# A change to a kernel

A Trainium2 kernel in raw Bass. Each change is traced through the code before it is run; then its result is given, and at the end why.

## The inputs

From the reference program:

~~~python
kernel_name = 'mk_gnn_preln_d1_gnn_r32_8099e9'
~~~

The reference program's inputs, by name, type and shape:

~~~text
x: float32 [50000, 128]
src: int32 [50000]
dst: int32 [50000]
edge_attr_128: float32 [50000, 128]
edge_type_8: int32 [50000]
L0_gnn_weight: float32 [2, 8, 128, 128]
L0_gnn_root: float32 [2, 128, 128]
L0_gnn_bias: float32 [2, 128]
L0_gnn_bn_gamma: float32 [2, 128]
L0_gnn_bn_beta: float32 [2, 128]
~~~

## The kernel

This version passes the check below. Parts that the changes do not touch are left out, as marked.

~~~python
import math
import concourse.bass as bass
from concourse import mybir
from contextlib import ExitStack
P = 128
FP32 = mybir.dt.float32
I32 = mybir.dt.int32
U32 = mybir.dt.uint32
BF16 = mybir.dt.bfloat16
ALU = mybir.AluOpType
ACT = mybir.ActivationFunctionType
BN_EPS = 1e-5
LN_EPS = 1e-5
def wait(eng, sem, value):
    if value > 0:
        eng.wait_ge(sem, value)
class Chain:
    def __init__(self, eng, sem):
        self.eng, self.sem, self.count = eng, sem, 0
    def mark(self, instruction):
        instruction.then_inc(self.sem, 1)
        self.count += 1
    def join(self):
        self.eng.wait_ge(self.sem, self.count)
    def link(self, instruction):
        self.mark(instruction)
        self.join()
def gnn_kernel(nc, x, src, dst, edge_attr, edge_type, weight, root, bias, gamma, beta, out):
    N, D = x.shape
    E = src.shape[0]
    L, R = weight.shape[0], weight.shape[1]
    assert D == P and edge_attr.shape == (E, D) and L == 2
    CW = 8
    F = -(-N // (P * CW)) * CW
    FE = F
    NC = F // CW
    PV = N - (P - 1) * F
    assert E == N and 0 < PV < F and PV % CW == 0
    FULL = PV // CW
    NROWS = P * (F + 2)
    PADDST = P * (F + 1)
    KEYS = (R + 1) * NROWS
    BIG = float(1 << 22)
    SPARE_ROW = P * F
    T = P - 1
    H = 4
    W4 = H * D
    NT = -(-E // T)
    NTP = -(-NT // P) * P
    NB = NTP // P
    NG = -(-NT // H)
    FULLB = NT // P
    assert NB == FULLB + 1 and T * (P * FULLB) + T < E
    REST = NT - FULLB * P
    ENDW = E - (T * (NT - 1) - 1)
    HB, XB, SM, OB = 27, 4, 3, 4
    LEAD, LAST_LEAD = (27, 9), 7
    SLOTS = 4
    AHEAD = 2
    RING = (HB, 10)
    HELD = [6 * i + 6 for i in range(8)]
    OWN_FIRST = [3 * i + 2 for i in range(11)]
    ZW = 14 * D
    ZN = F * D // ZW
    CZ = -(-((KEYS + P) // P) // ZW)
    KEPT = 38
    EARLY = [c for c in range(NC) if c % 2 == 1]
    NE = 2 * len(EARLY)
    ES = 4
    ROWS = [[c for c in range(NC) if c not in (HELD, OWN_FIRST)[l]] for l in range(2)]
    NR = [len(ROWS[l]) for l in range(2)]
    def own_half(g):
        k = (g - 6) // 4
        return k if g >= 6 and (g - 6) % 4 == 0 and k < 2 * len(OWN_FIRST) else None
    assert 6 + 4 * 2 * len(OWN_FIRST) <= NG
    def early_half(g):
        k = g // 2 - 1
        return k if g % 2 == 1 and 0 <= k < NE else None
    assert 2 * (NE - 1) + 3 < NG - 1
    ARENA = KEPT * CW * D
    def tiles(g):
        return [s * NG + g for s in range(H) if s * NG + g < NT]
    ORDER = [(g, t) for g in range(NG) for t in tiles(g)]
    assert sorted(t for g, t in ORDER) == list(range(NT)) and tiles(0) == [s * NG for s in range(H)]
    def sums_done(l, g):
        return l * NT + sum(len(tiles(k)) for k in range(g + 1))
    ctx = ExitStack()
    with ctx:
        def sb(name, shape, dt=FP32):
            return ctx.enter_context(nc.sbuf_tensor(name, shape, dt))
        def sem(name):
            return ctx.enter_context(nc.semaphore(name))
        def dram(name, shape):
            return nc.dram_tensor(name, shape, FP32, kind="Internal").ap()
# ... lines 95 to 100 left out
        arena = sb("arena", [P, ARENA])
        chunk_mem = sb("chunk_mem", [P, 2 * SLOTS * CW * D])
        used = {"arena": 0, "chunk": 0}
        def part(which, mem, shape, dt=FP32):
            n = math.prod(shape[1:])
            flat = mem[:, used[which]:used[which] + n]
            used[which] += n
            if dt != FP32:
                flat = flat.bitcast(dt)
            if len(shape) == 3:
                flat = flat.rearrange("p (a b) -> p a b", a=shape[1])
            if len(shape) == 4:
                flat = flat.rearrange("p (a b c) -> p a b c", a=shape[1], b=shape[2])
            return flat
        def early(shape, dt=FP32):
            return part("arena", arena, shape, dt)
        def setup(shape, dt=FP32):
            return part("chunk", chunk_mem, shape, dt)
# ... lines 119 to 122 left out
        w_sb = [early([P, R * D]) for l in range(L)]
# ... lines 124 to 130 left out
        J = H - 1
# ... lines 132 to 158 left out
        places_i = setup([P, P], I32)
        same_key = setup([P, D])
        junk = setup([P, D])
        near_i = sb("near_i", [P, 2], I32)
        tails = sb("tails", [P, 2, R])
        through = sb("through", [P, 2])
        carry_in = sb("carry_in", [P, 2, R])
        row_in = setup([P, 4, P])[0:R]
        row_carry = setup([P, 2, P + 1])[0:R]
        mk_mem = early([P, 2 * R * W4])
        used["mk"] = 0
        def before_mk(shape, dt=FP32):
            return part("mk", mk_mem, shape, dt)
        tm_src = before_mk([P, NB, P + 1], I32)
        tm_dst = before_mk([P, NB, P + 1], I32)
        tm_type = before_mk([P, NB, P + 1], I32)
        tm_inv = before_mk([P, NB, P])
        srcf = before_mk([P, NB, P])
        dstf = before_mk([P, NB, P + 1])
        slot = before_mk([P, NB, P])
        agree = before_mk([P, NB, P])
        back = before_mk([P, P])
        keep = before_mk([P, NB, P])
        kill = before_mk([P, NB, P])
        spare_i = before_mk([P, NB, P], I32)
        spare_row = before_mk([P, NB, P])
        src_t = early([P, NTP], U32)
        idx_t = early([P, NTP], U32)
        dst_t = early([P, NTP])
        ikey_t = early([P, NTP])
        inv_t = early([P, NTP])
        xb = early([P, XB, H, D])
        mt = early([P, 3, W4])
        rows_b = early([P, NB * P // 2])[:, :].bitcast(BF16).rearrange("p (b e) -> p b e", b=NB)
        iota_f = early([P, P])
        iota_i = setup([P, P], I32)
        ident_b = early([P, P // 2])[:, :].bitcast(BF16)
        mk = mk_mem.rearrange("p (s r n) -> p s r n", s=2, r=R)
        flags_from = used["arena"]
        sm = early([P, SM, W4])
        yb = early([P, 2, H, D])
        ob = early([P, OB, H, D])
        hb_from = used["arena"]
        hb = early([P, HB, H, D])
        assert flags_from + R * FE <= used["arena"]
        is_type = arena[:, flags_from:flags_from + R * FE].rearrange("p (r e) -> p r e", r=R)
        both = [mk_mem[:, a * NB * (P + 1):a * NB * (P + 1) + FE] for a in range(3)]
        both += [mk_mem[:, 3 * NB * (P + 1) + NB * P + a * (NB * P + 4):][:, 0:FE] for a in range(R - 3)]
        st6 = sb("st6", [P, CW, 6])
        mv = sb("mv", [P, CW, 2])
        ve = sb("ve", [P, CW])
        sd = sb("sd", [P, CW])
        rstd = sb("rstd", [P, 2, CW])
        nmr = sb("nmr", [P, 2, CW])
        xc = chunk_mem[:, 0:SLOTS * CW * D].rearrange("p (s c d) -> p s c d", s=SLOTS, d=D)
        ac = chunk_mem[:, SLOTS * CW * D:2 * SLOTS * CW * D].rearrange("p (s c d) -> p s c d", s=SLOTS, d=D)
        ht = sb("ht", [P, 2, CW * D])
        spare = sb("spare", [P, 2, CW * D])
        eh = spare[:, :, :].rearrange("p a (b c d) -> p (a b) c d", b=2, d=D)
        bstat = sb("bstat", [P, NC * 2, 6])
        bmv = sb("bmv", [P, 2])
        bsd = sb("bsd", [P, 1])
        bsq = sb("bsq", [P, 1])
        brs = sb("brs", [P, 1])
        mean_b = sb("mean_b", [P, 1])
        dev_b = sb("dev_b", [P, 1])
        kept = arena[:, 0:KEPT * CW * D].rearrange("p (k n) -> p k n", k=KEPT)
        assert used["arena"] <= ARENA and used["chunk"] <= 2 * SLOTS * CW * D, used
        assert hb_from + RING[1] * W4 <= (KEPT - 10) * CW * D and len(OWN_FIRST) <= 12
        def own_at(i):
            if i < 10:
                return kept[:, KEPT - 10 + i, :]
            return spare[:, i - 10, :]
        assert all(c < KEPT - 10 + i for i, c in enumerate(OWN_FIRST[:10])) and all(c < KEPT for c in OWN_FIRST)
        HELD_SLOTS = [k for k in range(NG - HB, NG) if k % HB % 2 == 0 and k % HB + 1 < HB][:len(HELD)]
        assert len(HELD_SLOTS) == len(HELD)
        def place(l, c):
            return ROWS[l].index(c) % SLOTS
        def rows_at(l, c):
            if l == 0 and c in HELD:
                k = HELD_SLOTS[HELD.index(c)] % HB
                return hb[:, k:k + 2, :, :].rearrange("p s c d -> p (s c) d")
            return xc[:, place(l, c), :, :]
        SPILLED = NC - KEPT - 2 - 2 - SLOTS
        assert SPILLED > 0 and SPILLED + 2 <= KEPT
        def flat_chunk(mem, s):
            return mem[:, s, :, :].rearrange("p c d -> p (c d)")
        def sums_at(c):
            k = c - KEPT
            if k < 0:
                return kept[:, c, :]
            if k < SPILLED + 2:
                return spare[:, k % 2, :]
            if c < NC - SLOTS:
                return flat_chunk(xc, place(1, c + 2))
            return flat_chunk(ac, c % SLOTS)
        def spilled(c):
            return 0 <= c - KEPT < SPILLED
        def sums_last(c):
            return kept[:, c - KEPT, :] if spilled(c) else sums_at(c)
        def x_last(c):
            s = c % SLOTS
            if s < 2:
                return xc[:, place(1, NC - 2 + s), :, :]
            return ht[:, s - 2, :].rearrange("p (c d) -> p c d", d=D)
        def pb(name):
            return ctx.enter_context(nc.psum_tensor(name, [P, W4], FP32))
        ps_t = [pb("ps_t0"), pb("ps_t1")]
        ps_y = [pb("ps_y0"), pb("ps_y1")]
        ps_o = [pb("ps_o0"), pb("ps_o1")]
        ps_s = [pb("ps_s0"), pb("ps_s1")]
        ps_turn, ps_type = ps_t[0], ps_s
# ... lines 271 to 304 left out
        tminv_in = sem("tminv_in")
        inv_ps = sem("inv_ps")
# ... lines 307 to 315 left out
        m_ready = sem("m_ready")
# ... lines 317 to 319 left out
        y_ps = sem("y_ps")
# ... lines 321 to 366 left out
        def row_dma(eng, tile, a, c, semaphore, load):
            n = P if c < FULL else P - 1
            far = bass.AP(a.tensor, c * CW * D, [[F * D, n], [1, CW * D]]).rearrange("p (c d) -> p c d", d=D)
            for lo, hi in ((0, 112), (112, n)):
                o, i = (tile[lo:hi], far[lo:hi]) if load else (far[lo:hi], tile[lo:hi])
                eng.dma_start(o, i).then_inc(semaphore, 16)
        def table_dma(eng, tile, a, c, semaphore, load):
            far = bass.AP(a.tensor, c * CW * D, [[F * D, P], [1, CW * D]])
            near = tile.rearrange("p c d -> p (c d)")
            o, i = (near, far) if load else (far, near)
            eng.dma_start(o, i).then_inc(semaphore, 16)
        def half_rows(k):
            c = EARLY[k // 2]
            return c * CW + (k % 2) * H, P if c < FULL else P - 1
        def rows_of(g):
            return len(tiles(g)) if early_half(g) is None else 2 * H
        def late_chunks(c):
            return sum(1 for k in range(c) if k not in EARLY)
        def rows_count(l, c):
            before = ROWS[0] if l == 1 else ROWS[0][:ROWS[0].index(c) + 1]
            n = sum(16 if k in EARLY else 32 for k in before if place(0, k) == place(l, c))
            return n if l == 0 else n + 16 * (ROWS[1].index(c) // SLOTS + 1)
        def turned_count(l, c):
            if l == 0:
                return c + 1
            return NC + sum(1 for k in ROWS[1] if k <= c)
        def slot_uses(gg, ring):
            return gg // ring + 1
        def hb_slot(gg):
            return gg % NG % RING[gg // NG]
        def got_count(gg):
            return 16 * sum(len(tiles(k % NG)) for k in range(gg + 1) if hb_slot(k) == hb_slot(gg))
        def tiles_done(gg, ring):
            return sum(len(tiles(k % NG)) for k in range(gg % ring, gg + 1, ring))
        def chunk_uses(c):
            return c // SLOTS + 1
        def xb_parts(g):
            ts = tiles(g)
            w = len(ts)
            if g == 0:
                return [(1, 113, 0, 1, 0), (113, P, 0, 1, 112), (0, P, 1, w - 1, T * ts[1] - 1)]
            if ts[-1] == NT - 1:
                return [(0, P, 0, w - 1, T * g - 1), (0, ENDW, w - 1, 1, T * (NT - 1) - 1)]
            return [(0, P, 0, w, T * g - 1)]
        def xb_count(gg):
            return 16 * sum(len(xb_parts(k % NG)) for k in range(gg % XB, gg + 1, XB))
        @block.sync
        def _(sp):
            def tile_rows(near, far, landed):
                sp.dma_start(near[:, 1:FULLB, :],
                             bass.AP(far.tensor, T * P - 1, [[T, P], [T * P, FULLB - 1], [1, P + 1]])).then_inc(landed, 16)
                for a, b in ((1, 113), (113, P)):
                    sp.dma_start(near[a:b, 0, :], bass.AP(far.tensor, T * a - 1, [[T, b - a], [1, P + 1]])).then_inc(landed, 16)
                sp.dma_start(near[0:1, 0, 1:P + 1], bass.AP(far.tensor, 0, [[P, 1], [1, P]])).then_inc(landed, 16)
                sp.dma_start(near[0:REST - 1, FULLB, :],
                             bass.AP(far.tensor, T * P * FULLB - 1, [[T, REST - 1], [1, P + 1]])).then_inc(landed, 16)
                sp.dma_start(near[REST - 1:REST, FULLB, 0:ENDW],
                             bass.AP(far.tensor, T * (NT - 1) - 1, [[P, 1], [1, ENDW]])).then_inc(landed, 16)
# ... lines 425 to 436 left out
            def edge_rows(g, l):
                gg = l * NG + g
                wait(sp, t_ready, gg - XB + 1)
                for lo, hi, j, w, e in xb_parts(g):
                    far = bass.AP(edge_attr.tensor, e * D, [[D, hi - lo], [T * NG * D, w], [1, D]])
                    sp.dma_start(xb[lo:hi, gg % XB, j:j + w, :], far).then_inc(xb_in[gg % XB], 16)
# ... lines 443 to 450 left out
            def half_out(k):
                sp.wait_ge(eh_ready, k + 1)
                sp.dma_start(bass.AP(hn_tab.tensor, half_rows(k)[0] * D, [[F * D, P], [1, H * D]]),
                             eh[:, k % ES, :, :].rearrange("p c d -> p (c d)")).then_inc(eh_out[k % ES], 16)
# ... lines 455 to 484 left out
                def node_rows(k):
                    c = ROWS[l][k]
                    s = place(l, c)
                    if k >= SLOTS:
                        sp.wait_ge(hT_ps, turned_count(l, ROWS[l][k - SLOTS]))
                    elif l == 1:
                        sp.wait_ge(hT_ps, NC)
                    if l == 0 and c not in EARLY:
                        row_dma(sp, xc[:, s, :, :], x, c, xc_in[s], True)
                    else:
                        table_dma(sp, xc[:, s, :, :], (hn_tab, h1_tab)[l], c, xc_in[s], True)
# ... lines 496 to 532 left out
        def _(pool):
# ... lines 534 to 545 left out
            def at(ap):
                return bass.IndirectOffsetOnAxis(ap=ap, axis=0)
            def gather(g, t, l):
                gg = l * NG + g
                if t == g:
                    if g >= RING[l]:
                        pool.wait_ge(tr_ps, gg - RING[l] + 1)
                pool.indirect_dma_start(out=hb[:, hb_slot(gg), t // NG, :], out_offset=None, in_=(x, h1_tab)[l],
                                        in_offset=at(src_t[:, t:t + 1])).then_inc(got[hb_slot(gg)], 16)
            def scatter(g, t, l, add):
                gg = l * NG + g
                if t == g:
                    pool.wait_ge(ob_ready, gg + 1)
                how = {"compute_op": ALU.add, "bounds_check": N - 1, "oob_is_err": False} if add else {}
                pool.indirect_dma_start(out=acc[l], out_offset=at(idx_t[:, t:t + 1]), in_=ob[:, gg % OB, t // NG, :],
                                        in_offset=None, **how).then_inc(scat_out[gg % OB], 16)
            def scatter_alone(g, t, l):
                gg = l * NG + g
                j = t // NG
                if j > 0:
                    pool.wait_ge(scat_out[gg % OB], 16 * (tiles_done(gg, OB) - len(tiles(g)) + j))
                elif gg > 0:
                    pool.wait_ge(scat_out[(gg - 1) % OB], 16 * tiles_done(gg - 1, OB))
                scatter(g, t, l, True)
            def gathers_before(n, l):
                first, least = LEAD[l] * H, LAST_LEAD * H
                return min(NT, first + n * (NT - first) // (NT - least))
            def join_streams(l):
                for s in range(OB):
                    last = max(k for k in range((l + 1) * NG) if k % OB == s)
                    pool.wait_ge(scat_out[s], 16 * tiles_done(last, OB))
                pool.wait_ge(join_at_ready, 1)
                pool.wait_ge(join_ready, l + 1)
                pool.indirect_dma_start(out=acc[l], out_offset=at(join_at[:, 0:1]), in_=join_sum[:, :], in_offset=None,
                                        bounds_check=N - 1, oob_is_err=False, compute_op=ALU.add).then_inc(joined, 16)
            pool.wait_ge(src_ready, 1)
            for g, t in ORDER[:gathers_before(0, 0)]:
# ... lines 583 to 602 left out
            with pool.If(unsorted > 0):
                pool.wait_ge(cidx_ready, 1)
                pool.wait_ge(counts_zero, 16 * CZ)
                for j in range(FE):
                    wait(pool, counted, 16 * j)
                    pool.indirect_dma_start(out=key_count, out_offset=at(add_i[:, j:j + 1]), in_=in_tile[:, j:j + 1],
                                            in_offset=None, compute_op=ALU.add).then_inc(counted, 16)
# ... lines 610 to 617 left out
        def _(dve):
# ... lines 619 to 628 left out
            v.memset(xb[:, 0:2, :, :], 0.0)
            v.memset(tm_inv[:, :, :], 0.0).then_inc(blank, 1)
            v.memset(zcol[:, :], 0.0)
            own.link(v.memset(ones[:, :], 1.0))
# ... lines 633 to 638 left out
            dve.wait_ge(cols_ps, 1)
            v.tensor_copy(src_t[:, :], ps_t[0][:, :]).then_inc(src_ready, 1)
            dve.wait_ge(tm_in, 16 * 12)
            own.link(v.tensor_copy(dstf[:, :, :], tm_dst[:, :, :]))
# ... lines 643 to 688 left out
            def scan(to, same, add, initial, way):
                return v.tensor_tensor_scan(to[:, way], same[:, way], add[:, way], initial, ALU.mult, ALU.add)
# ... lines 691 to 738 left out
                def over_equal(col, weights, how, val, n):
                    dve.wait_ge(keyb_ps, n + 1)
                    slow.link(v.tensor_scalar(same_key[:, :], ps_t[n % 2][:, 0:D], col, None, ALU.is_equal))
                    dve.sem_inc(keyb_read, 1)
                    slow.link(v.tensor_tensor_reduce(out=junk[:, :], in0=same_key[:, :], in1=weights[:, :], scale=1.0, scalar=0.0,
                                                     op0=ALU.mult, op1=how, accum_out=val))
# ... lines 745 to 757 left out
                slow.link(v.tensor_scalar(idx_t[:, :], firsts, BIG, None, ALU.add))
                slow.link(v.tensor_scalar(ikey_t[:, :], ikey_t[:, :], -1.0, float(P), ALU.mult, ALU.add))
                slow.link(v.memset(ikey_t[0:1, :], -1.0))
                slow.link(v.memset(join_row[:, :], BIG))
                dve.wait_ge(cnt_got, 16 * FE)
            dve.sem_inc(idx_ready, 1)
            dve.sem_inc(meta_ready, 1)
            own.link(v.tensor_scalar(total[:, :], total[:, :], 1.0, None, ALU.max))
            v.reciprocal(inv[:, :], total[:, :]).then_inc(inv_ready, 1)
            dve.wait_ge(inv_ps, 1)
            own.link(v.tensor_copy(inv_t[:, :], ps_y[0][:, :]))
            own.link(v.memset(inv_t[0:1, :], 1.0))
            dve.wait_ge(params_in, 16 * 5 * L)
            for l in range(L):
                ws = w_sb[l][:, 0:(R - 1) * D].rearrange("p (r o) -> p r o", o=D)
                ins = v.tensor_tensor(ws, ws, w_sb[l][:, (R - 1) * D:R * D].unsqueeze(1).to_broadcast([P, R - 1, D]), ALU.subtract)
            ins.then_inc(w_ready, 1)
            def flat(ap):
                return ap.rearrange("p c d -> p (c d)")
            def group_stats(g):
                dve.wait_ge(got[hb_slot(g)], got_count(g))
# ... lines 779 to 792 left out
            def group_scales(g):
                w = rows_of(g)
                wait(dve, h_ready, g - 1)
                dve.wait_ge(sd_ready, g + 1)
                own.link(v.reciprocal(rstd[:, g % 2, 0:w], sd[:, 0:w]))
                v.scalar_tensor_tensor(nmr[:, g % 2, 0:w], mv[:, 0:w, 0], -1.0, rstd[:, g % 2, 0:w],
                                       ALU.mult, ALU.mult).then_inc(rs_ready, 1)
            def edge_sum(g, l):
                gg = l * NG + g
                w = len(tiles(g))
                h4 = hb[:, hb_slot(gg), 0:w, :]
                x4 = xb[:, gg % XB, 0:w, :]
                if l == 0:
                    dve.wait_ge(h_ready, g + 1)
                    dve.wait_ge(xb_in[gg % XB], xb_count(gg))
                    v.tensor_tensor(flat(h4), flat(h4), flat(x4), ALU.add).then_inc(t_ready, 1)
                else:
                    dve.wait_ge(got[hb_slot(gg)], got_count(gg))
                    own.link(v.tensor_tensor(h4, h4, bn_b[:, 0, :].unsqueeze(1).to_broadcast([P, w, D]), ALU.mult))
                    own.link(v.tensor_tensor(h4, h4, bn_b[:, 1, :].unsqueeze(1).to_broadcast([P, w, D]), ALU.add))
                    dve.wait_ge(xb_in[gg % XB], xb_count(gg))
                    v.scalar_tensor_tensor(flat(h4), flat(h4), 0.0, flat(x4), ALU.max, ALU.add).then_inc(t_ready, 1)
            def by_type(g, l):
                gg = l * NG + g
                n = len(tiles(g)) * D
                dve.wait_ge(types_ps, gg + 1)
                dve.wait_ge(m_ready, gg + 1)
                wait(dve, y_ps, gg - 1)
                for r in range(R - 1):
                    ins = v.scalar_tensor_tensor(mk[:, gg % 2, r, 0:n], ps_type[gg % 2][:, 0:n], float(r), mt[:, gg % 3, 0:n],
                                                 ALU.is_equal, ALU.mult)
                ins.then_inc(mk_ready, 1)
            def same_node(g, l):
                gg = l * NG + g
                if gg >= SM:
                    k = gg - SM
                    dve.wait_ge(o_ps, sums_done(k // NG, k % NG))
                for t in tiles(g):
                    c = slice(t // NG * D, (t // NG + 1) * D)
                    ins = v.tensor_scalar(sm[:, gg % SM, c], iota_f[:, :], ikey_t[:, t:t + 1], inv_t[:, t:t + 1],
                                          ALU.is_equal, ALU.mult)
                ins.then_inc(s_ready, 1)
            def join_plan():
                own.link(v.tensor_tensor(join_same[:, :], join_row[:, 0:J - 1], join_row[:, 1:J], ALU.is_equal))
                own.mark(v.scalar_tensor_tensor(join_to[:, 0:J - 1], join_same[:, :], BIG, join_row[:, 0:J - 1], ALU.mult, ALU.add))
                own.mark(v.tensor_copy(join_to[:, J - 1:J], join_row[:, J - 1:J]))
                mix = join_mix[:, :, :].rearrange("p a b -> p (a b)")
                own.link(v.memset(mix, 0.0))
                own.mark(v.memset(mix[:, 0:J * J:J + 1], 1.0))
                own.mark(v.tensor_copy(mix[:, 1:J * J:J + 1], join_same[:, :]))
                own.link(v.tensor_tensor(mix[:, J - 1:J], join_same[:, 0:1], join_same[:, 1:2], ALU.mult))
                dve.sem_inc(join_set, 1)
            def join_rows():
                dve.wait_ge(join_to_ps, 1)
                v.tensor_copy(join_at[:, :], ps_t[1][0:J, 0:1]).then_inc(join_at_ready, 1)
            for l in range(L):
                for i in range(-3, NG):
# ... lines 850 to 852 left out
                        join_rows()
                    if l == 0 and i + 3 < NG:
                        group_stats(i + 3)
                    if i >= 0:
                        by_type(i, l)
                    if l == 0 and i + 3 < NG:
                        group_scales(i + 3)
                    if 0 <= i + 2 < NG:
                        edge_sum(i + 2, l)
                    if i >= 0:
                        same_node(i, l)
                def row_stats(c):
                    if c in HELD:
                        dve.wait_ge(held_in, 32 * len(HELD))
                    else:
                        dve.wait_ge(xc_in[place(0, c)], rows_count(0, c))
                    for j in range(CW):
                        own.mark(v.bn_stats(st6[:, j, :], rows_at(0, c)[:, j, :]))
                    own.join()
                    for j in range(CW):
                        own.mark(v.bn_aggr(mv[:, j, :], st6[:, j, :]))
                    own.join()
                    v.tensor_scalar(ve[:, :], mv[:, :, 1], LN_EPS, None, ALU.add).then_inc(nve_ready, 1)
                def row_scales(c):
                    u = late_chunks(c)
                    wait(dve, nh_ready, u - 1)
                    dve.wait_ge(nsd_ready, u + 1)
                    own.link(v.reciprocal(rstd[:, u % 2, :], sd[:, :]))
                    v.scalar_tensor_tensor(nmr[:, u % 2, :], mv[:, :, 0], -1.0, rstd[:, u % 2, :], ALU.mult, ALU.mult).then_inc(nrs_ready, 1)
                def add_own(c, l=l):
# ... lines 883 to 885 left out
                    for q in range(2):
                        rows = flat(ac[:, s, q * H:q * H + H, :])
                        if l == 1 and c in OWN_FIRST:
                            i = OWN_FIRST.index(c)
                            dve.wait_ge(first_ready, 2 * i + q + 1)
                            v.tensor_tensor(rows, rows, own_at(i)[:, q * W4:(q + 1) * W4], ALU.add).then_inc(sum_ready, 1)
                        else:
                            dve.wait_ge(own_ps, 2 * (turned_count(l, c) - 1) + q + 1)
                            v.tensor_tensor(rows, rows, ps_o[q][:, :], ALU.add).then_inc(sum_ready, 1)
                def features(c):
                    n = P if c < FULL else P - 1
                    for q in range(2):
                        if l == 0:
                            dve.wait_ge(sT_ps, c + 1)
                            rows = ps_s[q][:, :]
                        else:
                            dve.wait_ge(keep_ready, 2 * c + q + 1)
                            rows = sums_at(c)[:, q * W4:(q + 1) * W4]
                        ins = v.bn_stats(bstat[:, 2 * c + q, :], rows.rearrange("p (w d) -> p w d", d=D)[:, :, 0:n])
                        ins.then_inc(stat_read, 1)
                for c in range(NC + 4):
                    if l == 0 and c < NC and c not in EARLY:
# ... lines 908 to 929 left out
            for c in range(NC):
                s = c % SLOTS
                dve.wait_ge(x_in[s], 32 * chunk_uses(c))
                for q in range(2):
                    dve.wait_ge(fT_ps, 2 * c + q + 1)
                    rows = flat(x_last(c)[:, q * H:q * H + H, :])
                    v.tensor_tensor(rows, rows, ps_t[q][:, :], ALU.add).then_inc(f_ready, 1)
        @block.scalar
        def _(act):
# ... lines 939 to 958 left out
            def root_of(g):
                w = rows_of(g)
                act.wait_ge(ve_ready, g + 1)
                a_.activation(sd[:, 0:w], ve[:, 0:w], ACT.Sqrt).then_inc(sd_ready, 1)
            def normalised(g):
                act.wait_ge(rs_ready, g + 1)
                k = early_half(g)
                if k is not None:
                    for j in range(H):
                        row = eh[:, k % ES, j, :]
                        ins = a_.activation(row, row, ACT.Relu, scale=rstd[:, g % 2, H + j:H + j + 1],
                                            bias=nmr[:, g % 2, H + j:H + j + 1])
                    ins.then_inc(eh_ready, 1)
                for j in range(len(tiles(g))):
                    row = hb[:, hb_slot(g), j, :]
                    ins = a_.activation(row, row, ACT.Relu, scale=rstd[:, g % 2, j:j + 1], bias=nmr[:, g % 2, j:j + 1])
                ins.then_inc(h_ready, 1)
            def message(g, l):
                gg = l * NG + g
                n = len(tiles(g)) * D
                act.wait_ge(tr_ps, gg + 1)
                wait(act, y_ps, gg - 2)
                a_.activation(mt[:, gg % 3, 0:n], ps_turn[:, 0:n], ACT.Relu).then_inc(m_ready, 1)
            def products_out(g, l):
                gg = l * NG + g
                w = len(tiles(g))
                act.wait_ge(y_ps, gg + 1)
                if gg >= 2:
                    act.wait_ge(o_ps, sums_done((gg - 2) // NG, (gg - 2) % NG))
                a_.activation(yb[:, gg % 2, 0:w, :].rearrange("p w d -> p (w d)"), ps_y[gg % 2][:, 0:w * D],
                              ACT.Copy).then_inc(yb_ready, 1)
            def carry(g, l):
                gg = l * NG + g
                w = len(tiles(g))
                act.wait_ge(yb_ready, gg + 1)
                to = yb[0:1, gg % 2, 0:w, :].rearrange("p w d -> p (w d)")
                if g == 0:
                    a_.activation(to, zeros[0:1, 0:w * D], ACT.Copy).then_inc(carried, 1)
                else:
                    act.wait_ge(o_ps, sums_done(l, g - 1))
                    a_.activation(to, ps_o[(gg - 1) % 2][0:1, 0:w * D], ACT.Copy).then_inc(carried, 1)
            def sums_out(g, l):
                gg = l * NG + g
                w = len(tiles(g))
                act.wait_ge(o_ps, sums_done(l, g))
                if gg >= OB:
                    act.wait_ge(scat_out[gg % OB], 16 * tiles_done(gg - OB, OB))
                a_.activation(ob[:, gg % OB, 0:w, :].rearrange("p w d -> p (w d)"), ps_o[gg % 2][:, 0:w * D],
                              ACT.Copy).then_inc(ob_ready, 1)
            def first_turned(k):
                act.wait_ge(ownT_ps, k + 1)
                if k >= 2:
                    act.wait_ge(first_ps, k - 1)
                a_.activation(ht[:, k % 2, 0:W4], ps_t[1][:, :], ACT.Relu, scale=bn_col[:, 0, 0:1],
                              bias=bn_col[:, 0, 1:2]).then_inc(ownT_ready, 1)
            def first_out(k):
                act.wait_ge(first_ps, k + 1)
                a_.activation(own_at(k // 2)[:, k % 2 * W4:(k % 2 + 1) * W4], ps_t[1][:, :], ACT.Copy).then_inc(first_ready, 1)
            for l in range(L):
                for i in range(-3, NG + 2):
# ... lines 1019 to 1034 left out
                act.wait_ge(join_ps, l + 1)
                wait(act, joined, 16 * l)
                a_.activation(join_sum[:, :], ps_y[0][0:J, 0:D], ACT.Copy).then_inc(join_ready, 1)
                def own_rows(c, l=l):
                    u = turned_count(l, c) - 1
                    for q in range(2):
                        act.wait_ge(hT_ps, u + 1)
                        wait(act, own_ps, 2 * (u - 2) + q + 1)
                        part_ = ht[:, u % 2, q * W4:(q + 1) * W4]
                        if l == 0:
                            ins = a_.activation(part_, ps_t[q][:, :], ACT.Copy)
                        else:
                            ins = a_.activation(part_, ps_t[q][:, :], ACT.Relu, scale=bn_col[:, 0, 0:1], bias=bn_col[:, 0, 1:2])
                        ins.then_inc(hT_ready, 1)
                def rows_scaled(c):
                    u = late_chunks(c)
                    act.wait_ge(nrs_ready, u + 1)
                    for j in range(CW):
                        row = rows_at(0, c)[:, j, :]
                        ins = a_.activation(row, row, ACT.Relu, scale=rstd[:, u % 2, j:j + 1], bias=nmr[:, u % 2, j:j + 1])
                    ins.then_inc(nh_ready, 1)
                def store_sums(c):
                    s = c % SLOTS
                    act.wait_ge(sum_ready, 2 * c + 2)
                    table_dma(act, ac[:, s, :, :], h1_tab, c, h1_out[s], False)
                def keep_sums(c):
                    for q in range(2):
                        act.wait_ge(sT_ps, NC + c + 1)
                        k = c - KEPT
                        if 2 <= k < SPILLED + 2:
                            act.wait_ge(spill_out[k % 2], 16 * (k // 2))
                            act.wait_ge(stat_read, 2 * NC + 2 * (c - 2) + q + 1)
                        a_.activation(sums_at(c)[:, q * W4:(q + 1) * W4], ps_s[q][:, :], ACT.Copy).then_inc(keep_ready, 1)
                    if spilled(c):
                        act.wait_ge(keep_ready, 2 * c + 2)
                        act.dma_start(spill[:, k * CW * D:(k + 1) * CW * D], sums_at(c)).then_inc(spill_out[k % 2], 16)
                for c in range(NC + 3):
                    if l == 0:
                        if c < NC and c not in EARLY:
                            act.wait_ge(nve_ready, late_chunks(c) + 1)
                            a_.activation(sd[:, :], ve[:, :], ACT.Sqrt).then_inc(nsd_ready, 1)
                        if 0 <= c - 1 < NC:
                            own_rows(c - 1)
# ... lines 1078 to 1086 left out
                act.wait_ge(bn_var, l + 1)
                a_.activation(bsq[:, :], bsd[:, :], ACT.Sqrt).then_inc(bn_sd, 1)
            act.wait_ge(bn_ready, 2)
            for c in range(NC + 1):
                if c < NC:
                    if spilled(c):
                        act.wait_ge(spill_in[(c - KEPT) % 2], 16 * ((c - KEPT) // 2 + 1))
                    sums = sums_last(c)
                    for q in range(2):
                        part_ = sums[:, q * W4:(q + 1) * W4]
                        a_.activation(part_, part_, ACT.Identity, scale=bn_col[:, 1, 0:1], bias=bn_col[:, 1, 1:2]).then_inc(aff_ready, 1)
                if c >= 1:
                    s = (c - 1) % SLOTS
# ... lines 1100 to 1102 left out
        def _(pe):
            te = nc.tensor
            def on_all(to, col):
                return te.matmul(to, col.to_broadcast([P, P]), ident[:, :], start=True, stop=True)
            def cols(bank, of):
                for b in range(NB):
                    last = te.transpose(bank[:, b * P:(b + 1) * P], of[:, b, 0:P], ident[:, :])
                return last
            pe.wait_ge(consts, 6)
            pe.wait_ge(cols_ready, 1)
            cols(ps_t[0], srcf).then_inc(cols_ps, 1)
            pe.wait_ge(cols_ready, 2)
            cols(ps_t[1], dstf).then_inc(cols_ps, 1)
            pe.wait_ge(falls_ready, 1)
            te.matmul(ps_s[0][:, 0:1], ones[:, :], falls[:, :], start=True, stop=True).then_inc(flag_ps, 1)
            pe.wait_ge(cols_ready, 3)
            cols(ps_o[0], slot)
            cols(ps_y[0], kill)
            cols(ps_o[1], agree).then_inc(cols_ps, 1)
            pe.wait_ge(tails_ready, 1)
            for w in range(2):
# ... lines 1124 to 1135 left out
            pe.wait_ge(flag_ready, 1)
            unsorted = pe.value_load(flag_i[0:1, 0:1], min_val=0, max_val=1)
            with pe.If(unsorted > 0):
                pe.wait_ge(keys_ready, 1)
                for n in range(FE + NTP):
                    wait(pe, keyb_read, n - 1)
                    col = key[:, n:n + 1] if n < FE else dst_t[:, n - FE:n - FE + 1]
                    on_all(ps_t[n % 2][:, 0:D], col).then_inc(keyb_ps, 1)
                pe.wait_ge(keyb_read, FE + NTP)
            pe.wait_ge(tminv_in, 32)
            cols(ps_y[0], tm_inv).then_inc(inv_ps, 1)
            pe.wait_ge(params_in, 16 * 5 * L)
            pe.wait_ge(meta_ready, 1)
            pe.wait_ge(w_ready, 1)
            def turn(g, l):
                gg = l * NG + g
                pe.wait_ge(t_ready, gg + 1)
                wait(pe, m_ready, gg)
                for j in range(len(tiles(g))):
                    last = te.transpose(ps_turn[:, j * D:(j + 1) * D], hb[:, hb_slot(gg), j, :], ident[:, :])
                last.then_inc(tr_ps, 1)
            def spread(bank, g):
                for t in tiles(g):
                    j = t // NG
                    last = te.matmul(bank[:, j * D:(j + 1) * D], ident_b[:, t % P:t % P + 1].to_broadcast([P, P]),
                                     rows_b[:, t // P, :], start=True, stop=True)
                return last
            def types(g, l):
                gg = l * NG + g
                wait(pe, mk_ready, gg - 1)
                spread(ps_type[gg % 2], g).then_inc(types_ps, 1)
            def products(g, j, l):
                gg = l * NG + g
                if j >= len(tiles(g)):
                    return
                c = slice(j * D, (j + 1) * D)
                if j == 0:
                    pe.wait_ge(mk_ready, gg + 1)
                    wait(pe, yb_ready, gg - 1)
                for r in range(R - 1):
                    te.matmul(ps_y[gg % 2][:, c], mk[:, gg % 2, r, c], w_sb[l][:, r * D:(r + 1) * D], start=r == 0, stop=False)
                last = te.matmul(ps_y[gg % 2][:, c], mt[:, gg % 3, c], w_sb[l][:, (R - 1) * D:R * D], start=False, stop=True)
                if j == len(tiles(g)) - 1:
                    last.then_inc(y_ps, 1)
            def node_sums(g, l):
                gg = l * NG + g
                pe.wait_ge(s_ready, gg + 1)
                pe.wait_ge(carried, gg + 1)
                wait(pe, ob_ready, gg - 1)
                for j in range(len(tiles(g))):
                    c = slice(j * D, (j + 1) * D)
                    te.matmul(ps_o[gg % 2][:, c], sm[:, gg % SM, c], yb[:, gg % 2, j, :], start=True, stop=True).then_inc(o_ps, 1)
            def first_rows(k):
                i = k // 2
                pe.wait_ge(own_in[i % 2], 16 * (i // 2 + 1))
                wait(pe, first_ready, k)
                for j in range(H):
                    a = (k % 2 * H + j) * D
                    last = te.transpose(ps_t[1][:, j * D:(j + 1) * D], own_at(i)[:, a:a + D], ident[:, :])
                last.then_inc(ownT_ps, 1)
            def first_product(k):
                pe.wait_ge(ownT_ready, k + 1)
                for j in range(H):
                    last = te.matmul(ps_t[1][:, j * D:(j + 1) * D], ht[:, k % 2, j * D:(j + 1) * D], root_sb[:, D:2 * D],
                                     start=True, stop=True)
                last.then_inc(first_ps, 1)
            for l in range(L):
                for i in range(-2, NG + 1):
                    for j in range(H):
                        if l == 1 and j == 2 and own_half(i) is not None:
                            first_rows(own_half(i))
                        if l == 1 and j == 2 and i >= 2 and own_half(i - 2) is not None:
                            first_product(own_half(i - 2))
                        if 0 <= i < NG:
                            products(i, j, l)
                        if j == 1 and 0 <= i + 2 < NG:
                            types(i + 2, l)
                            turn(i + 2, l)
                    if i >= 1:
                        node_sums(i - 1, l)
                    if l == 0 and i == 10:
                        pe.wait_ge(join_set, 1)
                        te.matmul(ps_t[1][0:J, 0:1], join_to[:, :], ones[0:1, 0:1], start=True, stop=True).then_inc(join_to_ps, 1)
                pe.wait_ge(ob_ready, (l + 1) * NG)
                for s in range(J):
# ... lines 1221 to 1223 left out
                def rows_turned(c, l=l):
                    if l == 0 and c not in EARLY:
                        pe.wait_ge(nh_ready, late_chunks(c) + 1)
                    else:
                        pe.wait_ge(xc_in[place(l, c)], rows_count(l, c))
                    wait(pe, hT_ready, 2 * (turned_count(l, c) - 1))
                    for j in range(CW):
                        last = te.transpose(ps_t[j // H][:, (j % H) * D:(j % H + 1) * D], rows_at(l, c)[:, j, :], ident[:, :])
                    last.then_inc(hT_ps, 1)
                def own_product(c, l=l):
                    u = turned_count(l, c) - 1
                    for q in range(2):
                        pe.wait_ge(hT_ready, 2 * u + q + 1)
                        before = [k for k in ROWS[1] if k < c] if l == 1 else list(range(c))
                        if before or l == 1:
                            pe.wait_ge(sum_ready, 2 * (l * NC + (before[-1] if before else -1)) + q + 1)
                        for j in range(H):
                            k = (q * H + j) * D
                            last = te.matmul(ps_o[q][:, j * D:(j + 1) * D], ht[:, u % 2, k:k + D], root_sb[:, l * D:(l + 1) * D],
                                             start=True, stop=True)
                        last.then_inc(own_ps, 1)
                def sums_turned(c, l=l):
                    cc = l * NC + c
                    s = c % SLOTS
                    pe.wait_ge(sum_ready, 2 * cc + 2)
                    if l == 0:
                        wait(pe, stat_read, 2 * c)
                    else:
                        pe.wait_ge(stat_read, 2 * NC)
                        wait(pe, keep_ready, 2 * c)
                    for j in range(CW):
                        last = te.transpose(ps_s[j // H][:, (j % H) * D:(j % H + 1) * D], ac[:, s, j, :], ident[:, :])
                    last.then_inc(sT_ps, 1)
# ... lines 1257 to 1271 left out
            for c in range(NC):
                sums = sums_last(c)
                for q in range(2):
                    pe.wait_ge(aff_ready, 2 * c + q + 1)
                    wait(pe, f_ready, 2 * (c - 1) + q + 1)
                    for j in range(H):
                        a = (q * H + j) * D
                        last = te.transpose(ps_t[q][:, j * D:(j + 1) * D], sums[:, a:a + D], ident[:, :])
                    last.then_inc(fT_ps, 1)
_INS = ['x', 'src', 'dst', 'edge_attr_128', 'edge_type_8', 'L0_gnn_weight', 'L0_gnn_root', 'L0_gnn_bias',
        'L0_gnn_bn_gamma', 'L0_gnn_bn_beta']
def kernel(**inputs):
# ... lines 1284 to 1289 left out
    for name in _INS:
        a = _np.ascontiguousarray(inputs[name])
        arrays[f"in_{name}_dram"] = a
        args.append(nc.dram_tensor(f"in_{name}_dram", a.shape, _mybir.dt.from_np(a.dtype), kind="ExternalInput").ap())
    out = nc.dram_tensor("out_0_dram", inputs["x"].shape, _mybir.dt.float32, kind="ExternalOutput").ap()
# ... lines 1295 to 1298 left out
~~~

## The check

Each version is built for the chip and then run in the instruction-level simulator with its race detector on. The run must end, and the outputs must be finite and agree with the reference within bounds. A version can fail by a data race, a semaphore race, a deadlock, NaN or inf, wrong values, a read of memory that it has not written, or a refusal by the build. The simulator fills memory that was never written with NaN and refuses most reads of bytes that still belong to an earlier tile.

## Change 1, to the kernel above

~~~diff
--- before.py
+++ after.py
@@ -53,13 +53,13 @@
     assert NB == FULLB + 1 and T * (P * FULLB) + T < E
     REST = NT - FULLB * P
     ENDW = E - (T * (NT - 1) - 1)
-    HB, XB, SM, OB = 27, 4, 3, 4
-    LEAD, LAST_LEAD = (27, 9), 7
+    HB, XB, SM, OB = 20, 4, 3, 4
+    LEAD, LAST_LEAD = (20, 9), 7
     SLOTS = 4
     AHEAD = 2
-    RING = (HB, 10)
+    RING = (HB, 9)
     HELD = [6 * i + 6 for i in range(8)]
-    OWN_FIRST = [3 * i + 2 for i in range(11)]
+    OWN_FIRST = [3 * i + 2 for i in range(9)]
     ZW = 14 * D
     ZN = F * D // ZW
     CZ = -(-((KEYS + P) // P) // ZW)
@@ -165,7 +165,8 @@
         carry_in = sb("carry_in", [P, 2, R])
         row_in = setup([P, 4, P])[0:R]
         row_carry = setup([P, 2, P + 1])[0:R]
-        mk_mem = early([P, 2 * R * W4])
+        MK = 3
+        mk_mem = early([P, MK * (R - 1) * W4])
         used["mk"] = 0
         def before_mk(shape, dt=FP32):
             return part("mk", mk_mem, shape, dt)
@@ -188,12 +189,13 @@
         ikey_t = early([P, NTP])
         inv_t = early([P, NTP])
         xb = early([P, XB, H, D])
-        mt = early([P, 3, W4])
+        MT = 4
+        mt = early([P, MT, W4])
         rows_b = early([P, NB * P // 2])[:, :].bitcast(BF16).rearrange("p (b e) -> p b e", b=NB)
         iota_f = early([P, P])
         iota_i = setup([P, P], I32)
         ident_b = early([P, P // 2])[:, :].bitcast(BF16)
-        mk = mk_mem.rearrange("p (s r n) -> p s r n", s=2, r=R)
+        mk = mk_mem.rearrange("p (s r n) -> p s r n", s=MK, r=R - 1)
         flags_from = used["arena"]
         sm = early([P, SM, W4])
         yb = early([P, 2, H, D])
@@ -224,12 +226,13 @@
         dev_b = sb("dev_b", [P, 1])
         kept = arena[:, 0:KEPT * CW * D].rearrange("p (k n) -> p k n", k=KEPT)
         assert used["arena"] <= ARENA and used["chunk"] <= 2 * SLOTS * CW * D, used
-        assert hb_from + RING[1] * W4 <= (KEPT - 10) * CW * D and len(OWN_FIRST) <= 12
+        OWN_PLACES = 7
+        assert hb_from + RING[1] * W4 <= (KEPT - OWN_PLACES) * CW * D and len(OWN_FIRST) <= OWN_PLACES + 2
         def own_at(i):
-            if i < 10:
-                return kept[:, KEPT - 10 + i, :]
-            return spare[:, i - 10, :]
-        assert all(c < KEPT - 10 + i for i, c in enumerate(OWN_FIRST[:10])) and all(c < KEPT for c in OWN_FIRST)
+            if i < OWN_PLACES:
+                return kept[:, KEPT - OWN_PLACES + i, :]
+            return spare[:, i - OWN_PLACES, :]
+        assert all(c < KEPT - OWN_PLACES + i for i, c in enumerate(OWN_FIRST[:OWN_PLACES])) and all(c < KEPT for c in OWN_FIRST)
         HELD_SLOTS = [k for k in range(NG - HB, NG) if k % HB % 2 == 0 and k % HB + 1 < HB][:len(HELD)]
         assert len(HELD_SLOTS) == len(HELD)
         def place(l, c):
@@ -764,9 +767,10 @@
             dve.sem_inc(meta_ready, 1)
             own.link(v.tensor_scalar(total[:, :], total[:, :], 1.0, None, ALU.max))
             v.reciprocal(inv[:, :], total[:, :]).then_inc(inv_ready, 1)
-            dve.wait_ge(inv_ps, 1)
-            own.link(v.tensor_copy(inv_t[:, :], ps_y[0][:, :]))
-            own.link(v.memset(inv_t[0:1, :], 1.0))
+            def counts_in():
+                dve.wait_ge(inv_ps, 1)
+                own.link(v.tensor_copy(inv_t[:, :], ps_t[1][:, :]))
+                own.link(v.memset(inv_t[0:1, :], 1.0))
             dve.wait_ge(params_in, 16 * 5 * L)
             for l in range(L):
                 ws = w_sb[l][:, 0:(R - 1) * D].rearrange("p (r o) -> p r o", o=D)
@@ -817,9 +821,9 @@
                 n = len(tiles(g)) * D
                 dve.wait_ge(types_ps, gg + 1)
                 dve.wait_ge(m_ready, gg + 1)
-                wait(dve, y_ps, gg - 1)
+                wait(dve, y_ps, gg - MK + 1)
                 for r in range(R - 1):
-                    ins = v.scalar_tensor_tensor(mk[:, gg % 2, r, 0:n], ps_type[gg % 2][:, 0:n], float(r), mt[:, gg % 3, 0:n],
+                    ins = v.scalar_tensor_tensor(mk[:, gg % MK, r, 0:n], ps_type[gg % 2][:, 0:n], float(r), mt[:, gg % MT, 0:n],
                                                  ALU.is_equal, ALU.mult)
                 ins.then_inc(mk_ready, 1)
             def same_node(g, l):
@@ -859,6 +863,8 @@
                         group_scales(i + 3)
                     if 0 <= i + 2 < NG:
                         edge_sum(i + 2, l)
+                    if l == 0 and i == 0:
+                        counts_in()
                     if i >= 0:
                         same_node(i, l)
                 def row_stats(c):
@@ -977,8 +983,8 @@
                 gg = l * NG + g
                 n = len(tiles(g)) * D
                 act.wait_ge(tr_ps, gg + 1)
-                wait(act, y_ps, gg - 2)
-                a_.activation(mt[:, gg % 3, 0:n], ps_turn[:, 0:n], ACT.Relu).then_inc(m_ready, 1)
+                wait(act, y_ps, gg - MT + 1)
+                a_.activation(mt[:, gg % MT, 0:n], ps_turn[:, 0:n], ACT.Relu).then_inc(m_ready, 1)
             def products_out(g, l):
                 gg = l * NG + g
                 w = len(tiles(g))
@@ -1142,8 +1148,6 @@
                     col = key[:, n:n + 1] if n < FE else dst_t[:, n - FE:n - FE + 1]
                     on_all(ps_t[n % 2][:, 0:D], col).then_inc(keyb_ps, 1)
                 pe.wait_ge(keyb_read, FE + NTP)
-            pe.wait_ge(tminv_in, 32)
-            cols(ps_y[0], tm_inv).then_inc(inv_ps, 1)
             pe.wait_ge(params_in, 16 * 5 * L)
             pe.wait_ge(meta_ready, 1)
             pe.wait_ge(w_ready, 1)
@@ -1173,8 +1177,8 @@
                     pe.wait_ge(mk_ready, gg + 1)
                     wait(pe, yb_ready, gg - 1)
                 for r in range(R - 1):
-                    te.matmul(ps_y[gg % 2][:, c], mk[:, gg % 2, r, c], w_sb[l][:, r * D:(r + 1) * D], start=r == 0, stop=False)
-                last = te.matmul(ps_y[gg % 2][:, c], mt[:, gg % 3, c], w_sb[l][:, (R - 1) * D:R * D], start=False, stop=True)
+                    te.matmul(ps_y[gg % 2][:, c], mk[:, gg % MK, r, c], w_sb[l][:, r * D:(r + 1) * D], start=r == 0, stop=False)
+                last = te.matmul(ps_y[gg % 2][:, c], mt[:, gg % MT, c], w_sb[l][:, (R - 1) * D:R * D], start=False, stop=True)
                 if j == len(tiles(g)) - 1:
                     last.then_inc(y_ps, 1)
             def node_sums(g, l):
@@ -1201,6 +1205,9 @@
                 last.then_inc(first_ps, 1)
             for l in range(L):
                 for i in range(-2, NG + 1):
+                    if l == 0 and i == 0:
+                        pe.wait_ge(tminv_in, 32)
+                        cols(ps_t[1], tm_inv).then_inc(inv_ps, 1)
                     for j in range(H):
                         if l == 1 and j == 2 and own_half(i) is not None:
                             first_rows(own_half(i))
~~~

### Trace

1. The diff, hunk by hunk.
   - Constants: `HB` 27 to 20, `LEAD` (27, 9) to (20, 9), `RING` (27, 10) to (20, 9), `OWN_FIRST` 11 to 9 chunks. These touch the `hb` slots, `got`, `own_at` and `ROWS[1]`.
   - `mk_mem` goes from `2 * R * W4` to `MK * (R - 1) * W4`, MK=3. The `before_mk` parts still lie inside it.
   - `mt` gets 4 slots. `mk` is viewed as s=3, r=R-1.
   - `own_at` has 7 places in `kept`, then `spare`.
   - The DVE's `inv_t` fill becomes `counts_in()`, reading `ps_t[1]`, called at l=0, i=0 after `by_type(0)` and `edge_sum(2)`.
   - `by_type`, `message` and `products` use modulo MK and MT, the first two with new wait thresholds.
   - PE: `cols(ps_y[0], tm_inv)` is removed before the layers. `cols(ps_t[1], tm_inv)` is added at l=0, i=0.

2. Sizes. `inv_t` [P, NTP] was copied from a 512-wide bank, so NTP=512, NB=4, FULLB=3. The asserts fit N=50000: F=392, NC=49, NT=394, NG=99, FULL=27, SPILLED=3. The input name `edge_type_8` gives R=8. `mk_mem` grows from 8192 to 10752 elements, +2560; `mt` grows by 512; `hb` shrinks by 7*512=3584. The net is -512, so the `ARENA` assert that held before still holds.
   The other assert: the old one, with `hb_from` plus 5120 at most 28672, bounds `hb_from` by 23552. The new `hb_from` is 3072 higher, at most 26624; plus 9*512=4608 gives 31232, under 31*1024=31744. It closes.

3. Do the rings still work? Layer 0: `gathers_before(0, 0)` = 80 tiles, groups 0 to 19, all with `g < 20`, so no wait. Group 20 waits `tr_ps` >= 1; a middle group 50 waits 31; group 98 waits 79. Each names the turn of the slot's previous user. Layer 1: 36 tiles first, groups 0 to 8. The next tile, group 9, comes at n=2 (36 + 716//366 = 37) and waits `tr_ps` >= 99+1, which the first scatter already needs. No cycle arises there.
   `HELD_SLOTS` becomes 80, 82, ..., 94, giving slots 0 to 15 in pairs, eight of them. The held load's own wait is left out, so nothing is claimed about it.

4. The own places. Places 0 to 6 are `kept[31..37]`, starting at element 31744, above the nine-slot ring. `keep_sums(31+i)` overwrites them, while `add_own` reads them at chunk 3i+2, at most 20. Places 7 and 8 are `spare[0]`, `spare[1]` for chunks 23 and 26; `sums_at` first uses `spare` at c=38. `own_half` ends at g=6+4*17=74. `ROWS[1]` has 40 chunks, so 45 to 48 have places 0 to 3, distinct, with no later `node_rows` load into them. The loads themselves are left out.

5. Rotation by MK and MT. `by_type` gg overwrites the slot that products gg-3 read; those are done when `y_ps` reaches gg-2, and `wait(dve, y_ps, gg - MK + 1)` is gg-2. For gg=3 that is 1; for gg=197 it is 195. `message` overwrites the slot of gg-4 and waits `y_ps` >= gg-3; `by_type(gg-4)` is also done then, because `products` waited on `mk_ready`. `ps_type` is still guarded by `mk_ready` >= gg-1. These close.

6. Bank `ps_t[1]` at PE i=0. Its next writer is the `join_to` matmul at i=10. `counts_in` reads before `same_node(0)`, whose `s_ready` PE awaits in `node_sums(0)` at i=1. So that reuse is ordered. The transposes write all 512 columns, and `inv_t` is filled before `same_node(0)` reads it, with `own.link` joining both writes.

7. Waits that leave with the removed block. Formerly DVE ran `dve.wait_ge(inv_ps, 1)` before the layers, so every DVE instruction of the group loop came after PE had read `tm_inv`. Now `inv_ps` is awaited only inside `counts_in()`, after `by_type(0, 0)`. Who owns `tm_inv`'s bytes? `tm_inv = before_mk([P, NB, P])` comes fourth in `mk_mem`, after three [P, 4, 129] parts: 3*516=1548, so it spans elements 1548 to 2059.
   `mk` slot 0 is elements 0 to 3583: r=3 covers 1536 to 2047 and r=4 covers 2048 to 2559. Therefore `mk[:, 0, 3, 0:512]` and `mk[:, 0, 4, 0:512]` overwrite all of `tm_inv`.

8. Does some other wait put `by_type(0)` after the transposes? At gg=0 it waits `types_ps` >= 1, `m_ready` >= 1, and `wait(dve, y_ps, -2)`, which emits nothing. `types(0)` and `turn(0)` are issued by PE at i=-2, and `m_ready` 1 follows from that `turn(0)`. The transposes of `tm_inv` are issued at i=0, two iterations later, after `types(1)` and `turn(1)`. DVE may therefore write mk slot 0 while PE is still at i=-1 or stands at `pe.wait_ge(tminv_in, 32)`.

9. Is the opposite order enforced, so that it would merely be a wrong value? Before `cols(ps_t[1], tm_inv)` PE waits `t_ready` 2, from `edge_sum(1)` at DVE i=-1, `m_ready` 1 for `turn(1)`, and `tminv_in` 32. `types(1)` calls `wait(pe, mk_ready, 0)`, which is empty. `mk_ready` 1 is first awaited in `products(0, 0)`, after the transposes. So neither side waits for the other. The Trainium skill's overview states that the engines run in parallel and synchronise only through semaphores, and that unsynchronised access to the same memory is a hazard. This is an unordered DVE write against a PE read of the same SBUF bytes.

10. The load of `tm_inv` writes the same bytes. Its landing is signalled by `tminv_in`, whose only printed wait is PE's. The load's issue lines are left out, but no printed wait of DVE covers it. DVE's `inv_ready` increment comes before the layers and orders nothing after the landing.

11. Hang check. PE at i=0 needs `tminv_in`, which follows `inv_ready`, incremented before the layers. DVE's `by_type(0)` needs only PE work from i=-2. `counts_in` needs PE at i=0, which needs `t_ready` 2 and not 3. No cycle shows.

12. Weighing. Space, rings, rotation and bank reuse close. The moved transposes read `tm_inv` inside `mk_mem` with nothing to order them against `by_type(0)`, on every schedule. Wrong inverse counts or wrong messages may follow as values, but the unordered pair comes first in the run and a race detector should report it. The forecast is a data race on the SBUF bytes shared by `tm_inv` and mk slot 0.

Verdict before the run: it fails with a data race (chance of passing: 4 in 100).

### Result

The version failed with a data race.

~~~text
RaceCondition: Single-core race (core 0)
WRITE(arena) without proper synchronization with prior op READ(arena) which is PE instruction #52, but this WRITE is only synchronized with PE instructions through #43.
Prior Instruction I-35113 :  PE Matmult wait:S[tminv_in]>=32 out=[dt.float32@ps_t1_set:[[512, 128], [1, 128]]] in=[dt.float32@ident_set:[[128, 128], [1, 128]], dt.float32@arena_set+5388:[[38912, 128], [1, 128]]] start_tensor_calc=True stop_tensor_calc=True is_transpose=True tile_size=(128, 128) tile_position=(0, 0) 
Current Instruction I-20678 : DVE TensorScalarPtr out=[dt.float32@arena_set+5376:[[38912, 128], [1, 512]]] in=[dt.float32@ps_s0_set:[[512, 128], [1, 512]], 3, dt.float32@arena_set+19200:[[38912, 128], [1, 512]]] op0=AluOpType.is_equal reverse0=False op1=AluOpType.mult reverse1=False apply_transpose=False is_tensor_scalar_addr=False is_scalar_tensor_tensor=True is_tensor_tensor_scan=False negate_second_output=False 
~~~

## Trying a fix

Steps 7 to 9 found it. The READ at 5388 is the `tm_inv` transpose, PE #52; the WRITE at 5376 is `by_type(0, 0)` with r=3, ordered only through PE #43. Both fit `mk_mem` at 3840: 3840+1548 and 3840+1536. The repair needs bytes first overwritten after `counts_in()`.

~~~diff
--- before.py
+++ after.py
@@ -174,5 +174,7 @@
         tm_dst = before_mk([P, NB, P + 1], I32)
         tm_type = before_mk([P, NB, P + 1], I32)
-        tm_inv = before_mk([P, NB, P])
+        used["mk"] += NB * P
+        inv_from = MK * (R - 1) * W4 - NB * P
+        tm_inv = mk_mem[:, inv_from:inv_from + NB * P].rearrange("p (a b) -> p a b", a=NB)
         srcf = before_mk([P, NB, P])
         dstf = before_mk([P, NB, P + 1])
~~~

`tm_inv` moves to elements 10240 to 10751 of `mk_mem`, the r=6 part of mk slot 2. Its first writer is `by_type(2, 0)`, after `counts_in()` has awaited `inv_ps`, which also covers the load. The gap of 512 keeps `both` and the other parts, ending at 6288, in place; no space is added. The remaining risk is an order that left-out lines drew from the early `inv_ps` wait, or a second hidden fault. Chance of passing: 84 in 100.

The patched version passed the check.

The run confirms the new place for `tm_inv`: no race is left in the simulator; the patched version was not run on a chip. The patch cures the fault by placement. It adds no wait and gives up no part of the change. The safety now rests on the transposes of `tm_inv` at i=0 coming before `by_type(2, 0)`. A place outside `mk_mem` would not depend on that order. Whether left-out lines relied on the early `inv_ps` wait was a guess, and the check showed no such fault.

## Why change 1 failed

A wait orders the instructions behind it, including writes to other names that share its bytes. In the passing kernel, `dve.wait_ge(inv_ps, 1)` stood before the layers and so put every `mk` write after the transposes. The values on a chip can be wrong too: the overview page of the Trainium skill calls unsynchronised access to the same memory a real hazard, and the transposes could read message values as inverse counts.

The trace in hindsight. The forecast was right, by the true cause. Steps 7 to 9 decided it and hold. The mt address 19200 also confirms R=8, since 3840+10752+2560+2048=19200.

Steps 3 and 4 leave the held and own loads to left-out lines, which the passing run of the patched version supports in simulation only. Step 10's other pair, the `tm_inv` load against `by_type(0)`, has its issue lines left out and the message does not name it. The patched version no longer has it: `tm_inv` stays in `mk_mem`, but its new bytes are first overwritten after `inv_ps`, which follows PE's wait for the load.

To carry over. When a wait is moved later together with the read it covers, list every buffer that shares bytes with what that read uses, and check that every new writer of those bytes, on any engine, is still ordered after the read.
